# A change to a kernel

A Trainium2 kernel in Tile. Each change is traced through the code before it is run; then its result is given, and at the end why.

## The inputs

From the reference program:

~~~python
kernel_name = 'mk_cond_resid_d2_seqx_r8_66e575'
~~~

The reference program's inputs, by name, type and shape:

~~~text
x: float32 [8, 128, 512]
itok_B_0_15: int32 [8]
itok_Bx16_0_63: int32 [8, 16]
itok_B_207_1644: int32 [8]
L0_cond_weight: float32 [16, 512, 512]
L1_cond_Wq: float32 [4096, 512]
L1_cond_Wk: float32 [1024, 512]
L1_cond_Wv: float32 [1024, 512]
L1_cond_Wo: float32 [512, 4096]
L1_cond_q_norm_w: float32 [128]
L1_cond_k_norm_w: float32 [128]
L1_cond_k_cache: float32 [64, 32, 8, 128]
L1_cond_v_cache: float32 [64, 32, 8, 128]
~~~

## The kernel

This version passes the check below.

~~~python
import math
from contextlib import ExitStack
import numpy as np
import concourse.bass as bass
import concourse.tile as tile
from concourse import mybir
from concourse.masks import make_identity
from concourse._compat import with_exitstack
FP = mybir.dt.float32
FR = mybir.dt.float32r
BF = mybir.dt.bfloat16
I32 = mybir.dt.int32
AF = mybir.ActivationFunctionType
ALU = mybir.AluOpType
AX = mybir.AxisListType
PSUM = bass.MemoryType.PSUM
DRAM = bass.MemoryType.DRAM
P = 128
B = 8
S = 128
HID = 512
KC = HID // P
D = 128
H2 = D // 2
HQ, HK = 32, 8
REP = HQ // HK
PAGES, PSIZE, NPP = 64, 32, 16
L = NPP * PSIZE
LC = L // P
LA = L + S
NC = LA // P
NADAPT = 16
G = HK
WIN = (REP + 2) * D
THETA = 10000.0
EPS = 1e-6
SCALE = 1.0 / float(np.sqrt(D))
NEG = -1e30
TWO_PI_1 = 6.28125
TWO_PI_2 = math.floor((2 * math.pi - TWO_PI_1) * 2**20) / 2**20
TWO_PI_3 = 2 * math.pi - TWO_PI_1 - TWO_PI_2
ROUND = 1.5 * 2**23
PI_BELOW = 3.1415925
@with_exitstack
def lora_then_paged_attention(
    ctx: ExitStack,
    tc: tile.TileContext,
    x: bass.AP,
    x_t: bass.AP,
    adapter_ids: bass.AP,
    block_table: bass.AP,
    seqlens: bass.AP,
    lora_w: bass.AP,
    w_in: bass.AP,
    w_out: bass.AP,
    q_norm_w: bass.AP,
    k_norm_w: bass.AP,
    kv_cache: bass.AP,
    inv_freq: bass.AP,
    out: bass.AP,
):
    nc = tc.nc
    const = ctx.enter_context(tc.tile_pool(name="const", bufs=1))
    wts = ctx.enter_context(tc.tile_pool(name="wts", bufs=1))
    stage = ctx.enter_context(tc.tile_pool(name="stage", bufs=1))
    cache = ctx.enter_context(tc.tile_pool(name="cache", bufs=2))
    dram = ctx.enter_context(tc.tile_pool(name="dram", bufs=1, space=DRAM))
    ps_sc = ctx.enter_context(tc.tile_pool(name="ps_sc", bufs=2, space=PSUM))
    ps_tr = ctx.enter_context(tc.tile_pool(name="ps_tr", bufs=2, space=PSUM))
    ps_o = ctx.enter_context(tc.tile_pool(name="ps_o", bufs=1, space=PSUM))
    ps_mm = ctx.enter_context(tc.tile_pool(name="ps_mm", bufs=1, space=PSUM))
    ids_i = const.tile([1, B], I32, name="ids_i")
    nc.scalar.dma_start(out=ids_i, in_=adapter_ids.unsqueeze(0))
    bt_s = const.tile([1, B * NPP], I32, name="bt_s")
    nc.sync.dma_start(out=bt_s, in_=block_table.rearrange("b n -> (b n)").unsqueeze(0))
    acc = const.tile([P, B, HID], FP, name="acc")
    def split(hi, lo, src, hi_eng=None, lo_eng=None):
        (hi_eng or nc.scalar.copy)(hi, src)
        (lo_eng or nc.vector.tensor_tensor)(lo, src, hi.bitcast(FP), ALU.subtract)
    def products(psum, pairs):
        last = len(pairs) - 1
        for n, ((ah, al), (bh, bl)) in enumerate(pairs):
            nc.tensor.matmul(psum, lhsT=al, rhs=bh, start=(n == 0), stop=False)
            nc.tensor.matmul(psum, lhsT=ah, rhs=bl, start=False, stop=False)
            nc.tensor.matmul(psum, lhsT=ah, rhs=bh, start=False, stop=(n == last))
    kvs = [dram.tile([HK, NPP, 2, PSIZE * D], FP, name=f"kvs_{b}") for b in range(B)]
    def copy_page(b, j, eng):
        at = b * NPP + j
        page = eng.value_load(bt_s[0:1, at : at + 1], min_val=0, max_val=PAGES - 1)
        eng.dma_start(
            out=kvs[b][:, j],
            in_=kv_cache[bass.ds(page, 1)].rearrange("n h t f -> (n h) t f"),
        )
    raws = {}
    W = {}
    def load_in(g):
        raws["in", g] = stage.tile([P, KC, WIN], FP, tag="rin", name=f"rin_{g}")
        nc.sync.dma_start(out=raws["in", g], in_=w_in[g])
    def load_out(g):
        raws["out", g] = stage.tile([P, REP, HID], FP, tag="ro", name=f"ro_{g}")
        nc.sync.dma_start(out=raws["out", g], in_=w_out[g])
    def split_w(which, g, n):
        raw = raws[which, g][:, n, :]
        width = WIN if which == "in" else HID
        hi = wts.tile([P, width], FR, tag=f"{which}h{n}", name=f"{which}h_{g}_{n}")
        lo = wts.tile([P, width], FR, tag=f"{which}l{n}", name=f"{which}l_{g}_{n}")
        split(hi, lo, raw, lo_eng=(nc.gpsimd if n % 2 else nc.vector).tensor_tensor)
        W[which, n] = (hi, lo)
    x1s = [dram.tile([P, 2, KC, S], FP, name=f"x1s_{b}") for b in range(B)]
    first = {}
    def load_lora(b):
        wr = stage.tile([P, KC, HID], FP, tag="ro", name=f"lw_{b}")
        xt = stage.tile([P, KC, S], FP, tag="xt", name=f"xt_{b}")
        xn = stage.tile([P, HID], FP, tag="xn", name=f"xn_{b}")
        m = nc.scalar.value_load(ids_i[0:1, b : b + 1], min_val=0, max_val=NADAPT - 1)
        nc.scalar.dma_start(
            out=wr, in_=lora_w[bass.ds(m, 1)].rearrange("m p c o -> (m p) c o")
        )
        nc.scalar.dma_start(out=xt, in_=x_t[b])
        nc.scalar.dma_start(out=xn, in_=x[b])
        first[b] = (wr, xt, xn)
    def lora(b):
        wr, xt, xn = first.pop(b)
        xh = stage.tile([P, KC, S], FR, tag="xh", name=f"xh_{b}")
        xl = stage.tile([P, KC, S], FR, tag="xl", name=f"xl_{b}")
        split(xh, xl, xt)
        y = ps_mm.tile([P, HID], FP, tag="mm", name=f"y_{b}")
        for c in range(KC):
            wh = stage.tile([P, HID], FR, tag="lwh", bufs=2, name=f"lwh_{b}_{c}")
            wl = stage.tile([P, HID], FR, tag="lwl", bufs=2, name=f"lwl_{b}_{c}")
            split(wh, wl, wr[:, c], lo_eng=(nc.gpsimd if c % 2 else nc.vector).tensor_tensor)
            nc.tensor.matmul(y, lhsT=xl[:, c], rhs=wh, start=(c == 0), stop=False)
            nc.tensor.matmul(y, lhsT=xh[:, c], rhs=wl, start=False, stop=False)
            nc.tensor.matmul(y, lhsT=xh[:, c], rhs=wh, start=False, stop=(c == KC - 1))
            if c == 1:
                yield
        nc.vector.tensor_tensor(acc[:, b, :], y, xn, ALU.add)
        t = ps_tr.tile([P, 4, P], FP, tag="tr", name=f"x1t_{b}")
        for c in range(KC):
            nc.tensor.transpose(t[:, c, :], acc[:, b, c * P : (c + 1) * P], ident)
        x1 = cache.tile([P, 2, KC, S], FR, tag="x1", name=f"x1_{b}")
        split(x1[:, 0], x1[:, 1], t)
        nc.sync.dma_start(out=x1s[b], in_=x1.bitcast(FP))
        st[b].x1 = x1
        yield
    class Step:
        pass
    steps = [(g, b) for g in range(G) for b in range(B)]
    st = [Step() for _ in steps]
    load_lora(0)
    for j in range(NPP):
        copy_page(0, j, nc.sync)
    len_i = const.tile([P, B], I32, name="len_i")
    nc.scalar.dma_start(out=len_i, in_=seqlens.partition_broadcast(P))
    wn = const.tile([P, 2, D], FP, name="wn")
    nc.scalar.dma_start(out=wn[:, 0, :], in_=q_norm_w.partition_broadcast(P))
    nc.scalar.dma_start(out=wn[:, 1, :], in_=k_norm_w.partition_broadcast(P))
    ident = const.tile([P, P], FP, name="ident")
    make_identity(nc, ident)
    par = const.tile([P, 1], I32, name="par")
    nc.gpsimd.iota(par, pattern=[[0, 1]], base=0, channel_multiplier=1)
    CW = const.tile([P, 2, B, D], FP, name="CW")
    SW = const.tile([P, 2, B, D], FP, name="SW")
    mask = const.tile([P, B, LA], BF, name="mask")
    len_f = const.tile([P, B], FP, name="len_f")
    nc.vector.tensor_copy(len_f, len_i)
    with tc.tile_pool(name="rope", bufs=1) as rp:
        key_no = rp.tile([P, L], FP, name="key_no")
        nc.gpsimd.iota(
            key_no,
            pattern=[[1, L]],
            base=0,
            channel_multiplier=0,
            allow_small_or_imprecise_dtypes=True,
        )
        nc.gpsimd.memset(mask[:, :, L:LA], 0.0)
        for b in range(B):
            nc.vector.tensor_scalar(
                mask[:, b, 0:L], key_no, len_f[:, b : b + 1], NEG, ALU.is_ge, ALU.mult
            )
        ivf = rp.tile([P, H2], FP, name="ivf")
        nc.scalar.dma_start(out=ivf, in_=inv_freq.partition_broadcast(P))
        par_f = rp.tile([P, 1], FP, name="par_f")
        nc.vector.tensor_copy(par_f, par)
        pos = rp.tile([P, B], FP, name="pos")
        nc.vector.tensor_scalar(pos, len_f, par_f, None, ALU.add)
        ang = rp.tile([P, B, H2], FP, name="ang")
        nc.vector.tensor_tensor(
            ang,
            pos.unsqueeze(2).to_broadcast([P, B, H2]),
            ivf.unsqueeze(1).to_broadcast([P, B, H2]),
            ALU.mult,
        )
        turns = rp.tile([P, B, H2], FP, name="turns")
        nc.vector.tensor_scalar(turns, ang, 1.0 / (2 * math.pi), ROUND, ALU.mult, ALU.add)
        nc.vector.tensor_scalar(turns, turns, ROUND, None, ALU.subtract)
        for part in (TWO_PI_1, TWO_PI_2, TWO_PI_3):
            nc.vector.scalar_tensor_tensor(
                out=ang, in0=turns, scalar=-part, in1=ang, op0=ALU.mult, op1=ALU.add
            )
        nc.vector.tensor_scalar(ang, ang, PI_BELOW, -PI_BELOW, ALU.min, ALU.max)
        sin = rp.tile([P, B, H2], FP, name="sin")
        nc.scalar.activation(sin, ang, AF.Sin)
        cos = rp.tile([P, B, H2], FP, name="cos")
        nc.scalar.activation(cos, ang, AF.Abs)
        nc.vector.tensor_scalar(cos, cos, -1.0, math.pi / 2, ALU.mult, ALU.add)
        nc.scalar.activation(cos, cos, AF.Sin)
        for n in range(2):
            w1 = wn[:, n, 0:H2].unsqueeze(1).to_broadcast([P, B, H2])
            w2 = wn[:, n, H2:D].unsqueeze(1).to_broadcast([P, B, H2])
            nc.vector.tensor_tensor(CW[:, n, :, 0:H2], cos, w1, ALU.mult)
            nc.vector.tensor_tensor(CW[:, n, :, H2:D], cos, w2, ALU.mult)
            nc.vector.tensor_tensor(SW[:, n, :, H2:D], sin, w1, ALU.mult)
            nc.vector.tensor_tensor(SW[:, n, :, 0:H2], sin, w2, ALU.mult)
            nc.vector.tensor_scalar(SW[:, n, :, 0:H2], SW[:, n, :, 0:H2], -1.0, None, ALU.mult)
    mhalf = const.tile([P, REP + 1], FP, name="mhalf")
    nc.vector.memset(mhalf, -0.5)
    work = ctx.enter_context(tc.tile_pool(name="work", bufs=2))
    probs = ctx.enter_context(tc.tile_pool(name="probs", bufs=2 * REP))
    pts = ctx.enter_context(tc.tile_pool(name="pts", bufs=2))
    small = ctx.enter_context(tc.tile_pool(name="small", bufs=4))
    def load_cache(i):
        g, b = steps[i]
        s = st[i]
        s.kc = cache.tile([P, NPP, PSIZE], FP, tag="kc", name=f"kc_{i}")
        nc.sync.dma_start(
            out=s.kc, in_=kvs[b][g, :, 0].rearrange("n (d s) -> d n s", s=PSIZE)
        )
        s.vc = cache.tile([P, LC, D], FP, tag="vc", name=f"vc_{i}")
        v = kvs[b][g, :, 1].rearrange("(c q) (s d) -> q s c d", c=LC, s=PSIZE)
        for q in range(4):
            nc.sync.dma_start(out=s.vc[q * PSIZE : (q + 1) * PSIZE], in_=v[q])
    def rope(i, t, heads, table, dst, ss):
        g, b = steps[i]
        n = heads
        sq = work.tile([P, REP, D], FP, tag="sq", bufs=1, name=f"sq_{i}_{table}")
        nc.scalar.activation(sq[:, 0:n, :], t, AF.Square)
        nc.vector.tensor_tensor(
            dst, t, CW[:, table, b, :].unsqueeze(1).to_broadcast([P, n, D]), ALU.mult
        )
        sw = work.tile([P, REP, D], FP, tag="sw", bufs=1, name=f"sw_{i}_{table}")
        for lo, hi in ((0, H2), (H2, 0)):
            nc.vector.tensor_tensor(
                sw[:, 0:n, lo : lo + H2],
                t[:, :, hi : hi + H2],
                SW[:, table, b, lo : lo + H2].unsqueeze(1).to_broadcast([P, n, H2]),
                ALU.mult,
            )
        nc.gpsimd.tensor_tensor(dst, dst, sw[:, 0:n, :], ALU.add)
        nc.vector.tensor_reduce(ss, sq[:, 0:n, :], AX.X, ALU.add)
    def load_x1(i):
        if i < B:
            return
        s = st[i]
        s.x1 = cache.tile([P, 2, KC, S], FR, tag="x1", name=f"x1_{i}")
        nc.sync.dma_start(out=s.x1.bitcast(FP), in_=x1s[steps[i][1]])
    def x1_chunks(i, w):
        x1 = st[i].x1
        return [
            ((x1[:, 0, c, :], x1[:, 1, c, :]), tuple(t[:, w] for t in W["in", c]))
            for c in range(KC)
        ]
    def project_kv(i):
        g, b = steps[i]
        s = st[i]
        s.q = work.tile([P, REP + 1, D], FP, tag="q", bufs=1, name=f"q_{i}")
        s.ss = small.tile([P, REP + 1], FP, tag="ss", name=f"ss_{i}")
        s.kh = work.tile([P, LA], FR, tag="kh", name=f"kh_{i}")
        s.kl = work.tile([P, LA], FR, tag="kl", name=f"kl_{i}")
        s.nh = work.tile([P, D], FR, tag="nh", bufs=3, name=f"nh_{i}")
        s.nl = work.tile([P, D], FR, tag="nl", bufs=3, name=f"nl_{i}")
        y = ps_mm.tile([P, HID], FP, tag="mm", name=f"kv_{i}")
        products(y[:, 0 : 2 * D], x1_chunks(i, slice(REP * D, WIN)))
        t = y[:, 0:D].rearrange("p (h d) -> p h d", d=D)
        rope(i, t, 1, 1, s.q[:, REP : REP + 1, :], s.ss[:, REP : REP + 1])
        split(s.nh, s.nl, y[:, D : 2 * D])
    def project_q(i):
        g, b = steps[i]
        s = st[i]
        y = ps_mm.tile([P, HID], FP, tag="mm", name=f"pq_{i}")
        ch = x1_chunks(i, slice(0, REP * D))
        for n, c in enumerate(ch):
            (ah, al), (bh, bl) = c
            nc.tensor.matmul(y, lhsT=al, rhs=bh, start=(n == 0), stop=False)
            nc.tensor.matmul(y, lhsT=ah, rhs=bl, start=False, stop=False)
            nc.tensor.matmul(y, lhsT=ah, rhs=bh, start=False, stop=(n == KC - 1))
            if n == 1:
                yield
        t = y.rearrange("p (h d) -> p h d", d=D)
        rope(i, t, REP, 0, s.q[:, 0:REP, :], s.ss[:, 0:REP])
        s.rs = small.tile([P, REP + 1], FP, tag="rs", name=f"rs_{i}")
        nc.vector.tensor_scalar(s.ss, s.ss, 1.0 / D, EPS, ALU.mult, ALU.add)
        nc.gpsimd.tensor_tensor(s.rs, s.ss, mhalf, ALU.pow)
        s.qs = small.tile([P, REP], FP, tag="qs", name=f"qs_{i}")
        s.nqs = small.tile([P, REP], FP, tag="nqs", name=f"nqs_{i}")
        nc.vector.tensor_scalar(s.qs, s.rs[:, 0:REP], SCALE, None, ALU.mult)
        nc.vector.tensor_scalar(s.nqs, s.rs[:, 0:REP], -SCALE, None, ALU.mult)
        nc.gpsimd.tensor_scalar(
            s.q[:, REP, :], s.q[:, REP, :], s.rs[:, REP : REP + 1], 1.0, ALU.mult, ALU.mult
        )
        yield
    def split_values(i):
        s = st[i]
        s.vh = work.tile([P, LC, D], FR, tag="vh", name=f"vh_{i}")
        s.vl = work.tile([P, LC, D], FR, tag="vl", name=f"vl_{i}")
        split(s.vh, s.vl, s.vc, lo_eng=nc.gpsimd.tensor_tensor)
    def split_keys(i):
        s = st[i]
        split(
            s.kh[:, 0:L],
            s.kl[:, 0:L],
            s.kc.rearrange("p n s -> p (n s)"),
            lo_eng=nc.gpsimd.tensor_tensor,
        )
    def turn_qk(i):
        s = st[i]
        s.qh = work.tile([P, REP, S], FR, tag="qh", name=f"qh_{i}")
        s.ql = work.tile([P, REP, S], FR, tag="ql", name=f"ql_{i}")
        t = ps_tr.tile([P, 4, P], FP, tag="tr", name=f"qt_{i}")
        for h in range(REP):
            nc.tensor.transpose(t[:, h, :], s.q[:, h, :], ident)
        split(s.qh, s.ql, t)
        t = ps_tr.tile([P, 4, P], FP, tag="tr", name=f"kt_{i}")
        nc.tensor.transpose(t[:, 0, :], s.q[:, REP, :], ident)
        split(s.kh[:, L:LA], s.kl[:, L:LA], t[:, 0, :])
    HA = LA // 2
    def scores(i, r):
        g, b = steps[i]
        s = st[i]
        if r == 0:
            s.mx = small.tile([P, REP], FP, tag="mx", name=f"mx_{i}")
            s.nb = small.tile([P, REP], FP, tag="nb", name=f"nb_{i}")
            s.sm = small.tile([P, REP], FP, tag="sm", name=f"sm_{i}")
            s.rc = small.tile([P, REP], FP, tag="rc", name=f"rc_{i}")
            s.pr = []
        one = slice(r, r + 1)
        sc = ps_sc.tile([P, 2, 512], FP, tag="sc", name=f"sc_{i}_{r}")
        for n in range(2):
            keys = slice(n * HA, (n + 1) * HA)
            products(
                sc[:, n, 0:HA],
                [((s.qh[:, r, :], s.ql[:, r, :]), (s.kh[:, keys], s.kl[:, keys]))],
            )
        p = probs.tile([P, LA], FP, tag="p", name=f"p_{i}_{r}")
        nc.vector.tensor_tensor_reduce(
            out=p.rearrange("p (n k) -> p n k", n=2),
            in0=sc[:, :, 0:HA],
            in1=mask[:, b, :].rearrange("p (n k) -> p n k", n=2),
            scale=1.0,
            scalar=-3.0e38,
            op0=ALU.add,
            op1=ALU.max,
            accum_out=s.mx[:, one],
        )
        nc.vector.tensor_tensor(s.nb[:, one], s.mx[:, one], s.nqs[:, one], ALU.mult)
        nc.scalar.activation(
            p, p, AF.Exp, bias=s.nb[:, one], scale=s.qs[:, one], accum_out=s.sm[:, one]
        )
        nc.vector.reciprocal(s.rc[:, one], s.sm[:, one])
        nc.gpsimd.tensor_scalar(p, p, s.rc[:, one], 1.0, ALU.mult, ALU.mult)
        s.pr.append(p)
    def turn_p(i, c):
        s = st[i]
        if c == 0:
            s.pT = {}
            s.o = ps_o.tile([P, HID], FP, tag="mm", name=f"o_{i}")
        t = ps_tr.tile([P, 4, P], FP, tag="tr", name=f"pt_{i}_{c}")
        for r in range(REP):
            nc.tensor.transpose(t[:, r, :], s.pr[r][:, c * P : (c + 1) * P], ident)
        t = t.rearrange("p r q -> p (r q)")
        hi = pts.tile([P, REP * S], FR, tag="pth", name=f"pth_{i}_{c}")
        lo = pts.tile([P, REP * S], FR, tag="ptl", name=f"ptl_{i}_{c}")
        split(hi, lo, t)
        s.pT[c] = (hi, lo)
    def values(i, c):
        s = st[i]
        bh, bl = s.pT.pop(c)
        ah, al = (s.vh[:, c, :], s.vl[:, c, :]) if c < LC else (s.nh, s.nl)
        nc.tensor.matmul(s.o, lhsT=al, rhs=bh, start=(c == 0), stop=False)
        nc.tensor.matmul(s.o, lhsT=ah, rhs=bh, start=False, stop=False)
        nc.tensor.matmul(s.o, lhsT=ah, rhs=bl, start=False, stop=(c == NC - 1))
        if c == NC - 1:
            s.oh = work.tile([P, REP, S], FR, tag="oh", bufs=1, name=f"oh_{i}")
            s.ol = work.tile([P, REP, S], FR, tag="ol", bufs=1, name=f"ol_{i}")
            split(
                s.oh.rearrange("p r q -> p (r q)"), s.ol.rearrange("p r q -> p (r q)"), s.o
            )
    def output(i):
        g, b = steps[i]
        s = st[i]
        y = ps_mm.tile([P, HID], FP, tag="mm", name=f"out_{i}")
        for h in range(REP):
            ah, al = s.oh[:, h, :], s.ol[:, h, :]
            bh, bl = W["out", h]
            nc.tensor.matmul(y, lhsT=al, rhs=bh, start=(h == 0), stop=False)
            nc.tensor.matmul(y, lhsT=ah, rhs=bl, start=False, stop=False)
            nc.tensor.matmul(y, lhsT=ah, rhs=bh, start=False, stop=(h == REP - 1))
            if h == 1:
                yield
        if g < G - 1:
            nc.vector.tensor_tensor(acc[:, b, :], y, acc[:, b, :], ALU.add)
        else:
            r = work.tile([P, HID], FP, tag="r", bufs=1, name=f"r_{b}")
            nc.vector.tensor_tensor(r, y, acc[:, b, :], ALU.add)
            nc.sync.dma_start(out=out[b], in_=r)
        st[i] = None
        yield
    N = len(steps)
    def run(gen):
        for _ in gen:
            pass
    run(lora(0))
    load_in(0)
    load_lora(1)
    for c in range(KC):
        split_w("in", 0, c)
    for j in range(NPP):
        copy_page(1, j, nc.sync)
    load_cache(0)
    project_kv(0)
    run(project_q(0))
    run(lora(1))
    load_lora(2)
    for j in range(NPP):
        copy_page(2, j, nc.sync)
    load_cache(1)
    split_keys(0)
    turn_qk(0)
    project_kv(1)
    run(project_q(1))
    split_keys(1)
    turn_qk(1)
    run(lora(2))
    load_out(0)
    split_values(0)
    for h in range(REP):
        split_w("out", 0, h)
    for r in range(REP):
        scores(0, r)
    load_lora(3)
    for i, (g, b) in enumerate(steps):
        nxt, nn = i + 1 < N, i + 2 < N
        if b == 3 and g + 1 < G:
            load_in(g + 1)
        if b == 6 and g + 1 < G:
            load_out(g + 1)
        if i + 3 < B:
            for j in range(NPP):
                copy_page(i + 3, j, nc.sync)
        if nn:
            load_cache(i + 2)
        if i + 3 < N:
            load_x1(i + 3)
        first_layer = lora(i + 3) if i + 3 < B else iter(())
        proj = project_q(i + 2) if nn else iter(())
        outp = output(i - 1) if i else iter(())
        turn_p(i, 0)
        if nxt:
            split_values(i + 1)
        if nn:
            project_kv(i + 2)
        for c in range(NC):
            if c < 4 and nxt:
                scores(i + 1, c)
            if c + 1 < NC:
                turn_p(i, c + 1)
            values(i, c)
            if c in (0, 1):
                next(proj, None)
            if c in (2, 3):
                next(outp, None)
            if c in (3, 4):
                next(first_layer, None)
        if i + 4 < B:
            load_lora(i + 4)
        if b == B - 3 and g + 1 < G:
            for c in range(KC):
                split_w("in", g + 1, c)
        if b == 0 and g:
            for h in range(REP):
                split_w("out", g, h)
        if nn:
            split_keys(i + 2)
            turn_qk(i + 2)
    run(output(N - 1))
_OUT = ((B, S, HID), "float32")
def _inv_freq():
    e = np.arange(0, D, 2, dtype=np.float32) / np.float32(D)
    power = np.power(THETA, e.astype(np.float64)).astype(np.float32)
    return np.float32(1.0) / power
def _laid_out(inputs):
    a = {name: np.asarray(v) for name, v in inputs.items()}
    x = a["x"]
    lora = a["L0_cond_weight"].reshape(NADAPT, HID, KC, P)
    wq = a["L1_cond_Wq"].reshape(G, REP * D, KC, P)
    wk = a["L1_cond_Wk"].reshape(G, D, KC, P)
    wv = a["L1_cond_Wv"].reshape(G, D, KC, P)
    kv = np.stack(
        [
            a["L1_cond_k_cache"].transpose(0, 2, 3, 1).reshape(PAGES, HK, D * PSIZE),
            a["L1_cond_v_cache"].transpose(0, 2, 1, 3).reshape(PAGES, HK, PSIZE * D),
        ],
        axis=2,
    )
    laid = {
        "x": x,
        "x_t": x.reshape(B, S, KC, P).transpose(0, 3, 2, 1),
        "adapter_ids": a["itok_B_0_15"],
        "block_table": a["itok_Bx16_0_63"],
        "seqlens": a["itok_B_207_1644"],
        "lora_w": lora.transpose(0, 3, 2, 1),
        "w_in": np.concatenate([wq, wk, wv], axis=1).transpose(0, 3, 2, 1),
        "w_out": a["L1_cond_Wo"].reshape(HID, G, REP, D).transpose(1, 3, 2, 0),
        "q_norm_w": a["L1_cond_q_norm_w"],
        "k_norm_w": a["L1_cond_k_norm_w"],
        "kv_cache": kv,
        "inv_freq": _inv_freq(),
    }
    return {f"in_{name}_dram": np.ascontiguousarray(v) for name, v in laid.items()}
def kernel(**inputs):
    import concourse.bacc as bacc
    from concourse.bass_utils import run_bass_kernel_spmd
    nc = bacc.Bacc("TRN2", target_bir_lowering=False, num_devices=1)
    arrays = _laid_out(inputs)
    args = [
        nc.dram_tensor(name, a.shape, mybir.dt.from_np(a.dtype), kind="ExternalInput").ap()
        for name, a in arrays.items()
    ]
    shape, dtype = _OUT
    args.append(
        nc.dram_tensor("out_0_dram", shape, mybir.dt.from_np(np.dtype(dtype)), kind="ExternalOutput").ap()
    )
    with tile.TileContext(nc, schedule_with_timeline_sim=True) as tc:
        lora_then_paged_attention(tc, *args)
    r = run_bass_kernel_spmd(nc, [arrays], core_ids=[0])
    return r.results[0]["out_0_dram"]
~~~

## The check

Each version is built for the chip and then run in the instruction-level simulator with its race detector on. The run must end, and the outputs must be finite and agree with the reference within bounds. A version can fail by a data race, a semaphore race, a deadlock, NaN or inf, wrong values, a read of memory that it has not written, or a refusal by the build. The simulator fills memory that was never written with NaN and refuses most reads of bytes that still belong to an earlier tile. Tile gives a tile its slot at its first write; tiles of one tag take their slots in the order in which the code first writes them, while other ready work may be reordered; a deadlock over slots is found when the kernel is built. The race detector takes semaphore waits and drains, with what follows from them, as order. Queue order serves between TensorE's matmuls and transposes, except in the row-tile case below; on another engine it does not order a compute instruction's write after an earlier compute instruction's read, whatever the distance. It also counts as data races, when nothing orders them, two engines on one PSUM bank and 32-partition quadrant, reads included; two matmuls from different row tiles of one tiling mode into one bank and quadrant; and two Pool instructions in which different Q7 cores both read or both write the same 16 partitions, the cores being counted from each operand's start partition. A wait on an engine's compute instruction covers its earlier compute instructions. Most reads of SBUF or PSUM bytes last written under another tensor's name are refused, padding included.

## Change 1, to the kernel above

~~~diff
--- before.py
+++ after.py
@@ -31,7 +31,11 @@
 NC = LA // P
 NADAPT = 16
 G = HK
-WIN = (REP + 2) * D
+WQK = (REP + 1) * D
+WIN = WQK + D
+Q, R = 4, 32
+X = LA // Q
+ND = 2
 THETA = 10000.0
 EPS = 1e-6
 SCALE = 1.0 / float(np.sqrt(D))
@@ -106,7 +110,14 @@
         lo = wts.tile([P, width], FR, tag=f"{which}l{n}", name=f"{which}l_{g}_{n}")
         split(hi, lo, raw, lo_eng=(nc.gpsimd if n % 2 else nc.vector).tensor_tensor)
         W[which, n] = (hi, lo)
-    x1s = [dram.tile([P, 2, KC, S], FP, name=f"x1s_{b}") for b in range(B)]
+    CX = 2 * KC * S
+    cs = [dram.tile([P, CX + 4 * D], FP, name=f"cs_{b}") for b in range(B)]
+    def constants(i):
+        s = st[i]
+        t = cache.tile([P, CX + 4 * D], FR, tag="cs", name=f"cs_{i}")
+        s.x1 = t[:, 0:CX].rearrange("p (h c s) -> p h c s", h=2, c=KC)
+        s.tab = t[:, CX:].bitcast(FP).rearrange("p (t n d) -> p t n d", t=2, n=2)
+        return t
     first = {}
     def load_lora(b):
         wr = stage.tile([P, KC, HID], FP, tag="ro", name=f"lw_{b}")
@@ -121,13 +132,12 @@
         first[b] = (wr, xt, xn)
     def lora(b):
         wr, xt, xn = first.pop(b)
-        xh = stage.tile([P, KC, S], FR, tag="xh", name=f"xh_{b}")
-        xl = stage.tile([P, KC, S], FR, tag="xl", name=f"xl_{b}")
+        parts = stage.tile([P, 6, HID], FP, tag="rin", name=f"lp_{b}").bitcast(FR)
+        xh, xl = (parts[:, n].rearrange("p (c s) -> p c s", c=KC) for n in (4, 5))
         split(xh, xl, xt)
         y = ps_mm.tile([P, HID], FP, tag="mm", name=f"y_{b}")
         for c in range(KC):
-            wh = stage.tile([P, HID], FR, tag="lwh", bufs=2, name=f"lwh_{b}_{c}")
-            wl = stage.tile([P, HID], FR, tag="lwl", bufs=2, name=f"lwl_{b}_{c}")
+            wh, wl = parts[:, c % 2], parts[:, 2 + c % 2]
             split(wh, wl, wr[:, c], lo_eng=(nc.gpsimd if c % 2 else nc.vector).tensor_tensor)
             nc.tensor.matmul(y, lhsT=xl[:, c], rhs=wh, start=(c == 0), stop=False)
             nc.tensor.matmul(y, lhsT=xh[:, c], rhs=wl, start=False, stop=False)
@@ -138,10 +148,10 @@
         t = ps_tr.tile([P, 4, P], FP, tag="tr", name=f"x1t_{b}")
         for c in range(KC):
             nc.tensor.transpose(t[:, c, :], acc[:, b, c * P : (c + 1) * P], ident)
-        x1 = cache.tile([P, 2, KC, S], FR, tag="x1", name=f"x1_{b}")
-        split(x1[:, 0], x1[:, 1], t)
-        nc.sync.dma_start(out=x1s[b], in_=x1.bitcast(FP))
-        st[b].x1 = x1
+        at = constants(b)
+        split(st[b].x1[:, 0], st[b].x1[:, 1], t)
+        nc.sync.dma_start(out=cs[b][:, 0:CX], in_=at[:, 0:CX].bitcast(FP))
+        nc.sync.dma_start(out=at[:, CX:].bitcast(FP), in_=cs[b][:, CX:])
         yield
     class Step:
         pass
@@ -159,12 +169,11 @@
     make_identity(nc, ident)
     par = const.tile([P, 1], I32, name="par")
     nc.gpsimd.iota(par, pattern=[[0, 1]], base=0, channel_multiplier=1)
-    CW = const.tile([P, 2, B, D], FP, name="CW")
-    SW = const.tile([P, 2, B, D], FP, name="SW")
     mask = const.tile([P, B, LA], BF, name="mask")
     len_f = const.tile([P, B], FP, name="len_f")
     nc.vector.tensor_copy(len_f, len_i)
     with tc.tile_pool(name="rope", bufs=1) as rp:
+        tab = rp.tile([P, B, 2, 2, D], FP, name="tab")
         key_no = rp.tile([P, L], FP, name="key_no")
         nc.gpsimd.iota(
             key_no,
@@ -173,10 +182,16 @@
             channel_multiplier=0,
             allow_small_or_imprecise_dtypes=True,
         )
-        nc.gpsimd.memset(mask[:, :, L:LA], 0.0)
+        quads = mask.rearrange("p b (a x) -> p b a x", x=X)
+        nc.gpsimd.memset(quads[:, :, :, P:X], 0.0)
         for b in range(B):
             nc.vector.tensor_scalar(
-                mask[:, b, 0:L], key_no, len_f[:, b : b + 1], NEG, ALU.is_ge, ALU.mult
+                quads[:, b, :, 0:P],
+                key_no.rearrange("p (a x) -> p a x", x=P),
+                len_f[:, b : b + 1],
+                NEG,
+                ALU.is_ge,
+                ALU.mult,
             )
         ivf = rp.tile([P, H2], FP, name="ivf")
         nc.scalar.dma_start(out=ivf, in_=inv_freq.partition_broadcast(P))
@@ -208,17 +223,24 @@
         for n in range(2):
             w1 = wn[:, n, 0:H2].unsqueeze(1).to_broadcast([P, B, H2])
             w2 = wn[:, n, H2:D].unsqueeze(1).to_broadcast([P, B, H2])
-            nc.vector.tensor_tensor(CW[:, n, :, 0:H2], cos, w1, ALU.mult)
-            nc.vector.tensor_tensor(CW[:, n, :, H2:D], cos, w2, ALU.mult)
-            nc.vector.tensor_tensor(SW[:, n, :, H2:D], sin, w1, ALU.mult)
-            nc.vector.tensor_tensor(SW[:, n, :, 0:H2], sin, w2, ALU.mult)
-            nc.vector.tensor_scalar(SW[:, n, :, 0:H2], SW[:, n, :, 0:H2], -1.0, None, ALU.mult)
+            nc.vector.tensor_tensor(tab[:, :, 0, n, 0:H2], cos, w1, ALU.mult)
+            nc.vector.tensor_tensor(tab[:, :, 0, n, H2:D], cos, w2, ALU.mult)
+            nc.vector.tensor_tensor(tab[:, :, 1, n, H2:D], sin, w1, ALU.mult)
+            nc.vector.tensor_tensor(tab[:, :, 1, n, 0:H2], sin, w2, ALU.mult)
+        nc.vector.tensor_scalar(
+            tab[:, :, 1, :, 0:H2], tab[:, :, 1, :, 0:H2], -1.0, None, ALU.mult
+        )
+        for b in range(B):
+            nc.sync.dma_start(
+                out=cs[b][:, CX:], in_=tab[:, b].rearrange("p t n d -> p (t n d)")
+            )
     mhalf = const.tile([P, REP + 1], FP, name="mhalf")
     nc.vector.memset(mhalf, -0.5)
     work = ctx.enter_context(tc.tile_pool(name="work", bufs=2))
-    probs = ctx.enter_context(tc.tile_pool(name="probs", bufs=2 * REP))
+    probs = ctx.enter_context(tc.tile_pool(name="probs", bufs=2))
     pts = ctx.enter_context(tc.tile_pool(name="pts", bufs=2))
     small = ctx.enter_context(tc.tile_pool(name="small", bufs=4))
+    turned = ctx.enter_context(tc.tile_pool(name="turned", bufs=3, space=DRAM))
     def load_cache(i):
         g, b = steps[i]
         s = st[i]
@@ -227,76 +249,74 @@
             out=s.kc, in_=kvs[b][g, :, 0].rearrange("n (d s) -> d n s", s=PSIZE)
         )
         s.vc = cache.tile([P, LC, D], FP, tag="vc", name=f"vc_{i}")
-        v = kvs[b][g, :, 1].rearrange("(c q) (s d) -> q s c d", c=LC, s=PSIZE)
-        for q in range(4):
-            nc.sync.dma_start(out=s.vc[q * PSIZE : (q + 1) * PSIZE], in_=v[q])
-    def rope(i, t, heads, table, dst, ss):
-        g, b = steps[i]
-        n = heads
-        sq = work.tile([P, REP, D], FP, tag="sq", bufs=1, name=f"sq_{i}_{table}")
-        nc.scalar.activation(sq[:, 0:n, :], t, AF.Square)
-        nc.vector.tensor_tensor(
-            dst, t, CW[:, table, b, :].unsqueeze(1).to_broadcast([P, n, D]), ALU.mult
-        )
-        sw = work.tile([P, REP, D], FP, tag="sw", bufs=1, name=f"sw_{i}_{table}")
-        for lo, hi in ((0, H2), (H2, 0)):
-            nc.vector.tensor_tensor(
-                sw[:, 0:n, lo : lo + H2],
-                t[:, :, hi : hi + H2],
-                SW[:, table, b, lo : lo + H2].unsqueeze(1).to_broadcast([P, n, H2]),
-                ALU.mult,
+        for a in range(Q):
+            nc.sync.dma_start(
+                out=s.vc[a * R : (a + 1) * R],
+                in_=kvs[b][g, 4 * a : 4 * a + 4, 1].rearrange("c (s d) -> s c d", s=PSIZE),
             )
-        nc.gpsimd.tensor_tensor(dst, dst, sw[:, 0:n, :], ALU.add)
-        nc.vector.tensor_reduce(ss, sq[:, 0:n, :], AX.X, ALU.add)
-    def load_x1(i):
-        if i < B:
-            return
-        s = st[i]
-        s.x1 = cache.tile([P, 2, KC, S], FR, tag="x1", name=f"x1_{i}")
-        nc.sync.dma_start(out=s.x1.bitcast(FP), in_=x1s[steps[i][1]])
-    def x1_chunks(i, w):
-        x1 = st[i].x1
-        return [
-            ((x1[:, 0, c, :], x1[:, 1, c, :]), tuple(t[:, w] for t in W["in", c]))
-            for c in range(KC)
-        ]
-    def project_kv(i):
-        g, b = steps[i]
-        s = st[i]
-        s.q = work.tile([P, REP + 1, D], FP, tag="q", bufs=1, name=f"q_{i}")
-        s.ss = small.tile([P, REP + 1], FP, tag="ss", name=f"ss_{i}")
-        s.kh = work.tile([P, LA], FR, tag="kh", name=f"kh_{i}")
-        s.kl = work.tile([P, LA], FR, tag="kl", name=f"kl_{i}")
+    def turn(t, src, name):
+        d = turned.tile([P, Q * X], FP, tag="d", name=f"d_{name}")
+        nc.sync.dma_start(out=d, in_=src)
+        z = work.tile([P, Q, X], FP, tag="z", name=f"z_{name}")
+        runs = d.rearrange("(t i) (a x) -> a i t x", i=R, x=X)
+        for a in range(Q):
+            nc.sync.dma_start(out=z[a * R : (a + 1) * R], in_=runs[a])
+        nc.vector.transpose(
+            t.rearrange("p n (t i) -> p t n i", i=R),
+            z.rearrange("p t (n j) -> p t n j", j=R),
+        )
+    def load_constants(i):
+        if i >= B:
+            nc.sync.dma_start(out=constants(i).bitcast(FP), in_=cs[steps[i][1]])
+    def project(i):
+        s = st[i]
+        s.q = work.tile([P, Q, REP + 1, R], FP, tag="q", bufs=1, name=f"q_{i}")
+        s.kh = work.tile([P, Q, X], FR, tag="kh", name=f"kh_{i}")
+        s.kl = work.tile([P, Q, X], FR, tag="kl", name=f"kl_{i}")
         s.nh = work.tile([P, D], FR, tag="nh", bufs=3, name=f"nh_{i}")
         s.nl = work.tile([P, D], FR, tag="nl", bufs=3, name=f"nl_{i}")
-        y = ps_mm.tile([P, HID], FP, tag="mm", name=f"kv_{i}")
-        products(y[:, 0 : 2 * D], x1_chunks(i, slice(REP * D, WIN)))
-        t = y[:, 0:D].rearrange("p (h d) -> p h d", d=D)
-        rope(i, t, 1, 1, s.q[:, REP : REP + 1, :], s.ss[:, REP : REP + 1])
-        split(s.nh, s.nl, y[:, D : 2 * D])
-    def project_q(i):
-        g, b = steps[i]
-        s = st[i]
-        y = ps_mm.tile([P, HID], FP, tag="mm", name=f"pq_{i}")
-        ch = x1_chunks(i, slice(0, REP * D))
-        for n, c in enumerate(ch):
-            (ah, al), (bh, bl) = c
-            nc.tensor.matmul(y, lhsT=al, rhs=bh, start=(n == 0), stop=False)
-            nc.tensor.matmul(y, lhsT=ah, rhs=bl, start=False, stop=False)
-            nc.tensor.matmul(y, lhsT=ah, rhs=bh, start=False, stop=(n == KC - 1))
-            if n == 1:
-                yield
-        t = y.rearrange("p (h d) -> p h d", d=D)
-        rope(i, t, REP, 0, s.q[:, 0:REP, :], s.ss[:, 0:REP])
+        sq = work.tile([P, Q, REP + 1, R], FP, tag="sq", bufs=1, name=f"sq_{i}")
+        sw = work.tile([P, Q, REP + 1, R], FP, tag="sw", bufs=1, name=f"sw_{i}")
+        C = s.tab[:, 0].rearrange("p n (a j) -> p n a j", j=R)
+        T = s.tab[:, 1].rearrange("p n (a j) -> p n a j", j=R)
+        for half in range(2):
+            lo, width = (WQK // 2, WQK // 2 + D) if half == 0 else (0, WQK // 2)
+            y = ps_mm.tile([P, HID], FP, tag="mm", name=f"pq_{i}_{half}")
+            y = y[:, 0:width]
+            cols = slice(lo, lo + width)
+            products(
+                y,
+                [
+                    ((s.x1[:, 0, c, :], s.x1[:, 1, c, :]), tuple(t[:, cols] for t in W["in", c]))
+                    for c in range(KC)
+                ],
+            )
+            t = y[:, 0 : WQK // 2].rearrange("p (a h j) -> p a h j", a=2, j=R)
+            mine, other = (slice(2, 4), slice(0, 2)) if half == 0 else (slice(0, 2), slice(2, 4))
+            nc.scalar.activation(sq[:, mine], t, AF.Square)
+            for dst, tb, at in ((s.q, C, mine), (sw, T, other)):
+                nc.vector.tensor_tensor(
+                    dst[:, at, 0:REP],
+                    t[:, :, 0:REP],
+                    tb[:, 0, at].unsqueeze(2).to_broadcast([P, 2, REP, R]),
+                    ALU.mult,
+                )
+                nc.vector.tensor_tensor(dst[:, at, REP], t[:, :, REP], tb[:, 1, at], ALU.mult)
+            if half == 0:
+                split(s.nh, s.nl, y[:, WQK // 2 :])
+            yield
+        nc.gpsimd.tensor_tensor(s.q, s.q, sw, ALU.add)
+        ss = small.tile([P, REP + 1], FP, tag="ss", name=f"ss_{i}")
+        nc.vector.tensor_reduce(ss, sq.rearrange("p a h j -> p h a j"), AX.XY, ALU.add)
         s.rs = small.tile([P, REP + 1], FP, tag="rs", name=f"rs_{i}")
-        nc.vector.tensor_scalar(s.ss, s.ss, 1.0 / D, EPS, ALU.mult, ALU.add)
-        nc.gpsimd.tensor_tensor(s.rs, s.ss, mhalf, ALU.pow)
+        nc.vector.tensor_scalar(ss, ss, 1.0 / D, EPS, ALU.mult, ALU.add)
+        nc.gpsimd.tensor_tensor(s.rs, ss, mhalf, ALU.pow)
         s.qs = small.tile([P, REP], FP, tag="qs", name=f"qs_{i}")
         s.nqs = small.tile([P, REP], FP, tag="nqs", name=f"nqs_{i}")
         nc.vector.tensor_scalar(s.qs, s.rs[:, 0:REP], SCALE, None, ALU.mult)
         nc.vector.tensor_scalar(s.nqs, s.rs[:, 0:REP], -SCALE, None, ALU.mult)
         nc.gpsimd.tensor_scalar(
-            s.q[:, REP, :], s.q[:, REP, :], s.rs[:, REP : REP + 1], 1.0, ALU.mult, ALU.mult
+            s.q[:, :, REP], s.q[:, :, REP], s.rs[:, REP : REP + 1], 1.0, ALU.mult, ALU.mult
         )
         yield
     def split_values(i):
@@ -307,22 +327,20 @@
     def split_keys(i):
         s = st[i]
         split(
-            s.kh[:, 0:L],
-            s.kl[:, 0:L],
-            s.kc.rearrange("p n s -> p (n s)"),
+            s.kh[:, :, 0:P],
+            s.kl[:, :, 0:P],
+            s.kc.rearrange("p (a n) s -> p a (n s)", a=Q),
             lo_eng=nc.gpsimd.tensor_tensor,
         )
     def turn_qk(i):
         s = st[i]
         s.qh = work.tile([P, REP, S], FR, tag="qh", name=f"qh_{i}")
         s.ql = work.tile([P, REP, S], FR, tag="ql", name=f"ql_{i}")
-        t = ps_tr.tile([P, 4, P], FP, tag="tr", name=f"qt_{i}")
-        for h in range(REP):
-            nc.tensor.transpose(t[:, h, :], s.q[:, h, :], ident)
-        split(s.qh, s.ql, t)
-        t = ps_tr.tile([P, 4, P], FP, tag="tr", name=f"kt_{i}")
-        nc.tensor.transpose(t[:, 0, :], s.q[:, REP, :], ident)
-        split(s.kh[:, L:LA], s.kl[:, L:LA], t[:, 0, :])
+        t = work.tile([P, REP + 1, S], FP, tag="t", name=f"qt_{i}")
+        turn(t, s.q.rearrange("p a h j -> p (a h j)"), f"q_{i}")
+        split(s.qh, s.ql, t[:, 0:REP], lo_eng=nc.gpsimd.tensor_tensor)
+        new = t[:, REP].rearrange("p (a x) -> p a x", a=Q)
+        split(s.kh[:, :, P:X], s.kl[:, :, P:X], new)
     HA = LA // 2
     def scores(i, r):
         g, b = steps[i]
@@ -336,14 +354,19 @@
         one = slice(r, r + 1)
         sc = ps_sc.tile([P, 2, 512], FP, tag="sc", name=f"sc_{i}_{r}")
         for n in range(2):
-            keys = slice(n * HA, (n + 1) * HA)
+            a = slice(2 * n, 2 * n + 2)
             products(
                 sc[:, n, 0:HA],
-                [((s.qh[:, r, :], s.ql[:, r, :]), (s.kh[:, keys], s.kl[:, keys]))],
+                [
+                    (
+                        (s.qh[:, r, :], s.ql[:, r, :]),
+                        tuple(t[:, a].rearrange("p a x -> p (a x)") for t in (s.kh, s.kl)),
+                    )
+                ],
             )
-        p = probs.tile([P, LA], FP, tag="p", name=f"p_{i}_{r}")
+        u = probs.tile([P, LA], FP, tag="pd" if r < ND else "u", bufs=2 if r < ND else 1, name=f"u_{i}_{r}")
         nc.vector.tensor_tensor_reduce(
-            out=p.rearrange("p (n k) -> p n k", n=2),
+            out=u.rearrange("p (n k) -> p n k", n=2),
             in0=sc[:, :, 0:HA],
             in1=mask[:, b, :].rearrange("p (n k) -> p n k", n=2),
             scale=1.0,
@@ -353,38 +376,51 @@
             accum_out=s.mx[:, one],
         )
         nc.vector.tensor_tensor(s.nb[:, one], s.mx[:, one], s.nqs[:, one], ALU.mult)
+        p = u
+        if r >= ND:
+            p = probs.tile([P, LA], FP, tag="p", bufs=4, name=f"p_{i}_{r}")
         nc.scalar.activation(
-            p, p, AF.Exp, bias=s.nb[:, one], scale=s.qs[:, one], accum_out=s.sm[:, one]
+            p if r < ND else p.rearrange("p (c a j) -> p a c j", a=Q, j=R),
+            u if r < ND else u.rearrange("p (a c j) -> p a c j", a=Q, j=R),
+            AF.Exp,
+            bias=s.nb[:, one],
+            scale=s.qs[:, one],
+            accum_out=s.sm[:, one],
         )
         nc.vector.reciprocal(s.rc[:, one], s.sm[:, one])
         nc.gpsimd.tensor_scalar(p, p, s.rc[:, one], 1.0, ALU.mult, ALU.mult)
+        if r < ND:
+            if r == 0:
+                s.pdh = pts.tile([P, NC, ND, S], FR, tag="pdh", name=f"pdh_{i}")
+                s.pdl = pts.tile([P, NC, ND, S], FR, tag="pdl", name=f"pdl_{i}")
+            t = work.tile([P, NC, S], FP, tag="t", name=f"pt_{i}_{r}")
+            turn(t, p, f"p_{i}_{r}")
+            split(s.pdh[:, :, r], s.pdl[:, :, r], t, lo_eng=nc.gpsimd.tensor_tensor)
         s.pr.append(p)
     def turn_p(i, c):
         s = st[i]
         if c == 0:
             s.pT = {}
-            s.o = ps_o.tile([P, HID], FP, tag="mm", name=f"o_{i}")
+            s.o = ps_o.tile([P, REP, S], FP, tag="mm", name=f"o_{i}")
         t = ps_tr.tile([P, 4, P], FP, tag="tr", name=f"pt_{i}_{c}")
-        for r in range(REP):
-            nc.tensor.transpose(t[:, r, :], s.pr[r][:, c * P : (c + 1) * P], ident)
-        t = t.rearrange("p r q -> p (r q)")
-        hi = pts.tile([P, REP * S], FR, tag="pth", name=f"pth_{i}_{c}")
-        lo = pts.tile([P, REP * S], FR, tag="ptl", name=f"ptl_{i}_{c}")
-        split(hi, lo, t)
+        for r in range(ND, REP):
+            nc.tensor.transpose(t[:, r - ND, :], s.pr[r][:, c * P : (c + 1) * P], ident)
+        hi = pts.tile([P, REP - ND, S], FR, tag="pth", name=f"pth_{i}_{c}")
+        lo = pts.tile([P, REP - ND, S], FR, tag="ptl", name=f"ptl_{i}_{c}")
+        split(hi, lo, t[:, 0 : REP - ND])
         s.pT[c] = (hi, lo)
     def values(i, c):
         s = st[i]
-        bh, bl = s.pT.pop(c)
         ah, al = (s.vh[:, c, :], s.vl[:, c, :]) if c < LC else (s.nh, s.nl)
-        nc.tensor.matmul(s.o, lhsT=al, rhs=bh, start=(c == 0), stop=False)
-        nc.tensor.matmul(s.o, lhsT=ah, rhs=bh, start=False, stop=False)
-        nc.tensor.matmul(s.o, lhsT=ah, rhs=bl, start=False, stop=(c == NC - 1))
+        parts = ((s.o[:, 0:ND], (s.pdh[:, c], s.pdl[:, c])), (s.o[:, ND:REP], s.pT.pop(c)))
+        for n, (o, (bh, bl)) in enumerate(parts):
+            nc.tensor.matmul(o, lhsT=al, rhs=bh, start=(c == 0 and n == 0), stop=False)
+            nc.tensor.matmul(o, lhsT=ah, rhs=bl, start=False, stop=False)
+            nc.tensor.matmul(o, lhsT=ah, rhs=bh, start=False, stop=(c == NC - 1 and n == 1))
         if c == NC - 1:
             s.oh = work.tile([P, REP, S], FR, tag="oh", bufs=1, name=f"oh_{i}")
             s.ol = work.tile([P, REP, S], FR, tag="ol", bufs=1, name=f"ol_{i}")
-            split(
-                s.oh.rearrange("p r q -> p (r q)"), s.ol.rearrange("p r q -> p (r q)"), s.o
-            )
+            split(s.oh, s.ol, s.o)
     def output(i):
         g, b = steps[i]
         s = st[i]
@@ -417,19 +453,17 @@
     for j in range(NPP):
         copy_page(1, j, nc.sync)
     load_cache(0)
-    project_kv(0)
-    run(project_q(0))
+    run(project(0))
+    turn_qk(0)
     run(lora(1))
     load_lora(2)
     for j in range(NPP):
         copy_page(2, j, nc.sync)
     load_cache(1)
     split_keys(0)
-    turn_qk(0)
-    project_kv(1)
-    run(project_q(1))
+    run(project(1))
+    turn_qk(1)
     split_keys(1)
-    turn_qk(1)
     run(lora(2))
     load_out(0)
     split_values(0)
@@ -440,7 +474,7 @@
     load_lora(3)
     for i, (g, b) in enumerate(steps):
         nxt, nn = i + 1 < N, i + 2 < N
-        if b == 3 and g + 1 < G:
+        if b == 5 and g + 1 < G:
             load_in(g + 1)
         if b == 6 and g + 1 < G:
             load_out(g + 1)
@@ -450,15 +484,14 @@
         if nn:
             load_cache(i + 2)
         if i + 3 < N:
-            load_x1(i + 3)
+            load_constants(i + 3)
         first_layer = lora(i + 3) if i + 3 < B else iter(())
-        proj = project_q(i + 2) if nn else iter(())
+        proj = project(i + 2) if nn else iter(())
         outp = output(i - 1) if i else iter(())
         turn_p(i, 0)
         if nxt:
             split_values(i + 1)
-        if nn:
-            project_kv(i + 2)
+        next(proj, None)
         for c in range(NC):
             if c < 4 and nxt:
                 scores(i + 1, c)
@@ -467,6 +500,8 @@
             values(i, c)
             if c in (0, 1):
                 next(proj, None)
+                if c == 1 and nn:
+                    turn_qk(i + 2)
             if c in (2, 3):
                 next(outp, None)
             if c in (3, 4):
@@ -481,7 +516,6 @@
                 split_w("out", g, h)
         if nn:
             split_keys(i + 2)
-            turn_qk(i + 2)
     run(output(N - 1))
 _OUT = ((B, S, HID), "float32")
 def _inv_freq():
@@ -492,8 +526,9 @@
     a = {name: np.asarray(v) for name, v in inputs.items()}
     x = a["x"]
     lora = a["L0_cond_weight"].reshape(NADAPT, HID, KC, P)
-    wq = a["L1_cond_Wq"].reshape(G, REP * D, KC, P)
-    wk = a["L1_cond_Wk"].reshape(G, D, KC, P)
+    wq = a["L1_cond_Wq"].reshape(G, REP, Q, R, KC, P)
+    wk = a["L1_cond_Wk"].reshape(G, 1, Q, R, KC, P)
+    wqk = np.concatenate([wq, wk], axis=1).transpose(0, 2, 1, 3, 4, 5).reshape(G, WQK, KC, P)
     wv = a["L1_cond_Wv"].reshape(G, D, KC, P)
     kv = np.stack(
         [
@@ -509,7 +544,7 @@
         "block_table": a["itok_Bx16_0_63"],
         "seqlens": a["itok_B_207_1644"],
         "lora_w": lora.transpose(0, 3, 2, 1),
-        "w_in": np.concatenate([wq, wk, wv], axis=1).transpose(0, 3, 2, 1),
+        "w_in": np.concatenate([wqk, wv], axis=1).transpose(0, 3, 2, 1),
         "w_out": a["L1_cond_Wo"].reshape(HID, G, REP, D).transpose(1, 3, 2, 0),
         "q_norm_w": a["L1_cond_q_norm_w"],
         "k_norm_w": a["L1_cond_k_norm_w"],
~~~

### Trace

**1. Hunks in order.**
- Constants: `WQK`=640, `WIN`=768, `Q`=4, `R`=32, `X`=160, `ND`=2.
- `cs` replaces `x1s` in DRAM; `constants` makes a [128,1536] FR tile, tag `cs`, two slots.
- `lora` puts its splits in one `rin` tile; tags xh, xl, lwh and lwl go.
- `CW`/`SW` become `tab` in the rope pool, stored to `cs`. The mask is laid out in four groups of 160.
- `probs` becomes tags pd, u, p. A DRAM pool `turned` and a helper `turn` with tags d, z, t are added.
- `vc` rows are permuted; `project` merges the Q and KV projections; `turn_qk` uses `turn`.
- `scores`, `turn_p` and `values` handle heads 0-1 through `turn` and heads 2-3 through TensorE.
- The schedule moves `load_in` to b==5 and `turn_qk` to c==1. Host weights are permuted.

**2. The `cs` tables: written before read?** The rope block stores `cs[b][:, CX:]` for all b. `lora(0)` is defined earlier but runs only at `run(lora(0))`, after that block. CX=1024 and the tail is 512 = 2·2·128. `lora` writes 0:1024 and loads 1024:1536 of its tile. `load_constants(8)` reads the whole row of `cs[0]`, both halves written. The view (t n d) matches `tab[:, b]`, with t=0 cosine, t=1 sine. Bytes and names agree.

**3. `cs` slots.** cs_0 and cs_1 fill two slots; cs_2 in `lora(2)` needs `project(0)`, already run. At i=0, c=4, cs_3 takes cs_1's slot, whose `project(1)` is complete. At i=5, cs_8 takes cs_6's slot, consumed at i=4, while `project(7)` reads cs_7. No cycle.

**4. `rin`, one slot.** Size 6·512=3072 floats = 4·768. The order is lp_0, rin_0, lp_1, lp_2, lp_3 to lp_7 (i=0..4, c=3 and 4), then rin_1 at i=5. rin_0 is split for all c before lp_1 is written. `load_in(1)` at b==5 comes after lp_7 has ended at i=4, and `split_w("in", 1, ...)` ends the same trip. Had `load_in` stayed at b==3, it would sit between lora tiles; the move avoids that. In `lora`, wh uses rows 0/1, wl 2/3, xh 4, xl 5: disjoint.

**5. Weights against columns.** Host order is (a h j), then V. Half 0 takes columns 320..767: a=2,3 (320 wide) and V (128), 448 in one bank. Half 1 takes 0..319. V is read at `y[:, WQK // 2 :]`, 128 wide. For half 0, q gets `mine`=2:4 with C; sw gets `other`=0:2 with T[0:2], i.e. features 64..127 times the negated sine at 0..63. That is the old rotation. Half 1 mirrors it, so all of q, sw and sq is written before the Pool add. `AX.XY` over "p h a j" gives five sums. Every vector op has one PSUM input; Pool touches only SBUF.

**6. `turn` by indices.** z[32a+i, t, x] = src[32t+i, 160a+x]. VectorE's transpose works on independent 32×32 blocks, as the Trainium skill's VectorE page says. So t[32a+j, n, 32t+i] = src[32t+i, 160a+32n+j]. For q, n is the head and 32a+j the feature: right, n=4 being the key. All four quadrants of z are written by four DMAs. Views are [128,4,5,32] on both sides. Whether the builder takes three free dimensions here the Trainium skill does not say; shapes and dtypes agree.

**7. Key order.** Position 160a+x: for x<128, cached key 128a+x (`kc` as (a n) s); x≥128, new key 32a+x-128. The mask compares `key_no` in 128-groups and zeroes the last 32: consistent. For heads 0-1, chunk c, partition 32a+j holds x=32c+j: page 4a+c, slot j. `vc[a*R+s, c]` loads page 4a+c, slot s. Chunk 4 is new key 32a+j, row 32a+j of `nh`. For heads 2-3 the Exp writes p as (c a j), so TensorE's chunk c has partition 32a+j too. Both paths agree.

**8. Slots of scores.** pd (2): released after the DMA into d; `s.pr` keeps only an unused Python reference. u (1): released after Exp. p (4): p_i_2, p_i_3 and the two of i+1. pdh/pdl (2): i and i+1. z (2) and d, which is in DRAM, are consumed within each turn, t (2) by the splits right after it. kh_{i+2}, first written at c==1 of trip i, takes kh_i's slot, whose scores ran in trip i-1; `split_keys` later fills columns 0:128. qh is the same. nh (3) covers i..i+2. `project` yields three times: before the loop, at c=0 and at c=1, so q is complete before `turn_qk`. Nothing waits on itself.

**9. Two column groups in one bank of `s.o`.** Only c=0, n=0 has start=True. It clears the bits of the bank over all quadrants; heads 2-3 then find clear bits and overwrite. The PSUM page names just this idiom. Could the heads 2-3 matmul be scheduled first, since pdh comes through DMAs? Then stale bits would make it add. Tile tracks same-bank pairs at bank level and leaves two TensorE instructions queue order in code order, which would hold this. It is the softest point. At c=4 all 512 columns have been accumulated.

**10. Space, in bytes.**
- const 32+512+16384+32+1024+512+32+10240+32+32 = 28832
- wts 40960
- stage 12288+8192+2048+2048 = 24576
- cache 12288+4096+4096 = 20480
- work: z 5120, q 2560, kh/kl 10240, nh/nl 3072, sq/sw 5120, vh/vl 8192, qh/ql 8192, t 5120, oh/ol 4096, r 2048 = 53760
- probs 5120+2560+10240 = 17920
- pts 20480+4096 = 24576
- small 8·4·32 = 1024

The total is 212128 against about 208 KiB; about 700 remain. The same sum before the change is 211616. It fits, unless hidden constants take more than what remains. The rope peak is about 114848+27000, far lower. PSUM is 4+2+1+1 = 8 banks.

**11. Remaining accesses.** `split_w("in")` at the end of b=5 follows `project` of b=7. turn_p reads only t[:, 0:2], which is written. The DMA into d, those out and the transpose are linked by Tile's dependencies on d and z; their waits are full completions, as same-queue order would not suffice. All Pool operands start at partition 0.

**12. Weighing.** No fault was found. The riskiest new access is the heads 2-3 accumulation without its own start, closed by `start=(c == 0 and n == 0)` issued first into that bank. Behind it come the about 700 spare bytes and the block transpose's views. The forecast is a pass.

Verdict before the run: it passes the check (chance of passing: 77 in 100).

### Result

The version passed the check.

## Why change 1 passed

A near version deadlocked:

~~~text
DeadlockException: Deadlock detected!
Tile xt_7_2926 (needed by I-2938, InstDMACopy from kernel.py::130) is waiting for a slot of tag 'xt' of pool 'stage' (bufs=1); all of that tag's slots are held by xt_6_2464.
Tile lp_6_2880 (needed by I-2881, InstTensorCopy from kernel.py::82) is waiting for a slot of tag 'rin' of pool 'stage' (bufs=1); all of that tag's slots are held by rin_1_2480.
Tile lw_7_2925 (needed by I-2937, InstDMACopy from kernel.py::127) is waiting for a slot of tag 'ro' of pool 'stage' (bufs=1); all of that tag's slots are held by lw_6_2463.
[cut]
~~~

From that version to this one:

~~~diff
--- before.py
+++ after.py
@@ -413,11 +413,9 @@
         s = st[i]
         ah, al = (s.vh[:, c, :], s.vl[:, c, :]) if c < LC else (s.nh, s.nl)
-        for o, (bh, bl) in (
-            (s.o[:, 0:ND], (s.pdh[:, c], s.pdl[:, c])),
-            (s.o[:, ND:REP], s.pT.pop(c)),
-        ):
-            nc.tensor.matmul(o, lhsT=al, rhs=bh, start=(c == 0), stop=False)
+        parts = ((s.o[:, 0:ND], (s.pdh[:, c], s.pdl[:, c])), (s.o[:, ND:REP], s.pT.pop(c)))
+        for n, (o, (bh, bl)) in enumerate(parts):
+            nc.tensor.matmul(o, lhsT=al, rhs=bh, start=(c == 0 and n == 0), stop=False)
             nc.tensor.matmul(o, lhsT=ah, rhs=bl, start=False, stop=False)
-            nc.tensor.matmul(o, lhsT=ah, rhs=bh, start=False, stop=(c == NC - 1))
+            nc.tensor.matmul(o, lhsT=ah, rhs=bh, start=False, stop=(c == NC - 1 and n == 1))
         if c == NC - 1:
             s.oh = work.tile([P, REP, S], FR, tag="oh", bufs=1, name=f"oh_{i}")
@@ -477,5 +475,5 @@
     for i, (g, b) in enumerate(steps):
         nxt, nn = i + 1 < N, i + 2 < N
-        if b == 3 and g + 1 < G:
+        if b == 5 and g + 1 < G:
             load_in(g + 1)
         if b == 6 and g + 1 < G:
~~~

The easiest place to break is the single `rin` slot of pool `stage` (bufs=1). Change 1 makes `lora` take its split space there (`tag="rin", name=f"lp_{b}"`), beside the weight tiles `rin_{g}`. Tiles of one tag are first written in code order, as the check states.

In the passing version the order is lp_0, rin_0, lp_1, lp_2, then lp_3 to lp_7 in trips 0 to 4. `if b == 5 and g + 1 < G:` puts rin_1 in trip 5, after lp_7, and `split_w("in", g + 1, c)` ends that trip and frees it.

The near version has `b == 3`, so rin_1 is written in trip 3, between lp_5 and lp_6. Its last reader is still `split_w` at the end of trip 5, under `b == B - 3`. The message shows lp_6 waiting for a slot held by rin_1. The other lines that differ set `start` and `stop` in `values`; they write no new tile, so they have no part in this deadlock. With `start=(c == 0)` on both column groups, the second group's start would have cleared the first group's bits in the shared bank, a separate fault that the build stopped short of showing.

The cycle likely closes through the `wts` tags, which also have one slot. The split for g=1 overwrites weights that `project(7)` must read first. `project(7)` needs the x1 that `lora(7)` makes, and xt_7 and lw_7 wait for xt_6 and lw_6, which `lora(6)` cannot finish reading without lp_6. The message is cut and does not print the `wts` link. The rule comes from the code and the message.

The trace in hindsight. The forecast was right. Step 4 decided it: it lists the `rin` order and says of `b==3` that rin_1 "would sit between lora tiles", which is where the near version deadlocked. It stopped short of following the cycle through `wts`.



The recount gives 212128 bytes against about 208 KiB, so about 700 remain, and 211616 before the change. The result settles, for build and simulator, step 10's doubt about hidden constants and step 6's about the transpose views. Step 9's order of the two groups in `s.o` gave right values in this run; it rested on an account of Tile's same-bank tracking and on TensorE queue order. No run on a chip is shown.

To carry over. When a change puts a second kind of tile on a one-slot tag, list the tag's first writes in code order, and check that each tile's last reader does not depend on a tile that comes later in that list.
